# Warm-up matmuls on TensorE, a reordered first-tile transpose sequence, and products of the last tile on GpSimd in the reused one-hot buffer

A Trainium2 kernel in raw Bass, reviewed for correctness before it was run.

## The reference

~~~python
import numpy as np
import jax
import jax.numpy as jnp
def _softmax(x, axis=-1):
    return jax.nn.softmax(x, axis=axis)
def _gelu(x):
    return jax.nn.gelu(x, approximate=True)
def _silu(x):
    return jax.nn.silu(x)
def _sigmoid(x):
    return jax.nn.sigmoid(x)
def _layernorm(x, axis=-1, eps=1e-05):
    m = jnp.mean(x, axis=axis, keepdims=True)
    v = jnp.var(x, axis=axis, keepdims=True)
    return (x - m) / jnp.sqrt(v + eps)
def _scatter_add(tgt, idx, src, axis=0):
    return tgt.at[idx].add(src)
def _segment_sum(src, seg, n):
    return jax.ops.segment_sum(src, seg, n)
kernel_name = 'mk_dlrm_tower_d1_rec_r8_8823ed'
def setup_inputs(seed: int=0):
    np.random.seed(seed)
    _w = jnp.asarray
    def _rec_inputs():
        import jax
        import jax.numpy as jnp
        _tk = jax.random.key(seed)
        dense_ctx = jax.random.normal(jax.random.fold_in(_tk, 190), (2048, 16), jnp.float32)
        ids = jnp.stack([jax.random.randint(jax.random.fold_in(_tk, 200 + f), (2048,), 0, v, jnp.int32) for f, v in enumerate([12500, 1000, 1250, 1000, 1000, 12500, 1250, 125000, 125000, 12500, 12500, 1000, 1250, 125000, 1250, 125000, 1250, 125000, 1000, 1250, 1250, 1250, 1250, 1000, 1000, 1250, 12500, 125000, 12500, 125000, 125000, 125000])], axis=1)
        tbl_0 = 0.05 * jax.random.normal(jax.random.fold_in(_tk, 500 + 0), (12500, 16), jnp.float32)
        tbl_1 = 0.05 * jax.random.normal(jax.random.fold_in(_tk, 500 + 1), (1000, 16), jnp.float32)
        tbl_2 = 0.05 * jax.random.normal(jax.random.fold_in(_tk, 500 + 2), (1250, 16), jnp.float32)
        tbl_3 = 0.05 * jax.random.normal(jax.random.fold_in(_tk, 500 + 3), (1000, 16), jnp.float32)
        tbl_4 = 0.05 * jax.random.normal(jax.random.fold_in(_tk, 500 + 4), (1000, 16), jnp.float32)
        tbl_5 = 0.05 * jax.random.normal(jax.random.fold_in(_tk, 500 + 5), (12500, 16), jnp.float32)
        tbl_6 = 0.05 * jax.random.normal(jax.random.fold_in(_tk, 500 + 6), (1250, 16), jnp.float32)
        tbl_7 = 0.05 * jax.random.normal(jax.random.fold_in(_tk, 500 + 7), (125000, 16), jnp.float32)
        tbl_8 = 0.05 * jax.random.normal(jax.random.fold_in(_tk, 500 + 8), (125000, 16), jnp.float32)
        tbl_9 = 0.05 * jax.random.normal(jax.random.fold_in(_tk, 500 + 9), (12500, 16), jnp.float32)
        tbl_10 = 0.05 * jax.random.normal(jax.random.fold_in(_tk, 500 + 10), (12500, 16), jnp.float32)
        tbl_11 = 0.05 * jax.random.normal(jax.random.fold_in(_tk, 500 + 11), (1000, 16), jnp.float32)
        tbl_12 = 0.05 * jax.random.normal(jax.random.fold_in(_tk, 500 + 12), (1250, 16), jnp.float32)
        tbl_13 = 0.05 * jax.random.normal(jax.random.fold_in(_tk, 500 + 13), (125000, 16), jnp.float32)
        tbl_14 = 0.05 * jax.random.normal(jax.random.fold_in(_tk, 500 + 14), (1250, 16), jnp.float32)
        tbl_15 = 0.05 * jax.random.normal(jax.random.fold_in(_tk, 500 + 15), (125000, 16), jnp.float32)
        tbl_16 = 0.05 * jax.random.normal(jax.random.fold_in(_tk, 500 + 16), (1250, 16), jnp.float32)
        tbl_17 = 0.05 * jax.random.normal(jax.random.fold_in(_tk, 500 + 17), (125000, 16), jnp.float32)
        tbl_18 = 0.05 * jax.random.normal(jax.random.fold_in(_tk, 500 + 18), (1000, 16), jnp.float32)
        tbl_19 = 0.05 * jax.random.normal(jax.random.fold_in(_tk, 500 + 19), (1250, 16), jnp.float32)
        tbl_20 = 0.05 * jax.random.normal(jax.random.fold_in(_tk, 500 + 20), (1250, 16), jnp.float32)
        tbl_21 = 0.05 * jax.random.normal(jax.random.fold_in(_tk, 500 + 21), (1250, 16), jnp.float32)
        tbl_22 = 0.05 * jax.random.normal(jax.random.fold_in(_tk, 500 + 22), (1250, 16), jnp.float32)
        tbl_23 = 0.05 * jax.random.normal(jax.random.fold_in(_tk, 500 + 23), (1000, 16), jnp.float32)
        tbl_24 = 0.05 * jax.random.normal(jax.random.fold_in(_tk, 500 + 24), (1000, 16), jnp.float32)
        tbl_25 = 0.05 * jax.random.normal(jax.random.fold_in(_tk, 500 + 25), (1250, 16), jnp.float32)
        tbl_26 = 0.05 * jax.random.normal(jax.random.fold_in(_tk, 500 + 26), (12500, 16), jnp.float32)
        tbl_27 = 0.05 * jax.random.normal(jax.random.fold_in(_tk, 500 + 27), (125000, 16), jnp.float32)
        tbl_28 = 0.05 * jax.random.normal(jax.random.fold_in(_tk, 500 + 28), (12500, 16), jnp.float32)
        tbl_29 = 0.05 * jax.random.normal(jax.random.fold_in(_tk, 500 + 29), (125000, 16), jnp.float32)
        tbl_30 = 0.05 * jax.random.normal(jax.random.fold_in(_tk, 500 + 30), (125000, 16), jnp.float32)
        tbl_31 = 0.05 * jax.random.normal(jax.random.fold_in(_tk, 500 + 31), (125000, 16), jnp.float32)
        _rk = jax.random.fold_in(_tk, 7)
        W_top1 = 0.0441942 * jax.random.normal(jax.random.fold_in(_tk, 801), (512, 512), jnp.float32)
        W_top2 = 0.0441942 * jax.random.normal(jax.random.fold_in(_tk, 802), (512, 256), jnp.float32)
        W_top3 = 0.0625 * jax.random.normal(jax.random.fold_in(_tk, 803), (256, 1), jnp.float32)
        b_top1 = jnp.zeros((512,), jnp.float32)
        b_top2 = jnp.zeros((256,), jnp.float32)
        return (dense_ctx, ids, tbl_0, tbl_1, tbl_2, tbl_3, tbl_4, tbl_5, tbl_6, tbl_7, tbl_8, tbl_9, tbl_10, tbl_11, tbl_12, tbl_13, tbl_14, tbl_15, tbl_16, tbl_17, tbl_18, tbl_19, tbl_20, tbl_21, tbl_22, tbl_23, tbl_24, tbl_25, tbl_26, tbl_27, tbl_28, tbl_29, tbl_30, tbl_31, W_top1, b_top1, W_top2, b_top2, W_top3)
    dense_ctx, ids, tbl_0, tbl_1, tbl_2, tbl_3, tbl_4, tbl_5, tbl_6, tbl_7, tbl_8, tbl_9, tbl_10, tbl_11, tbl_12, tbl_13, tbl_14, tbl_15, tbl_16, tbl_17, tbl_18, tbl_19, tbl_20, tbl_21, tbl_22, tbl_23, tbl_24, tbl_25, tbl_26, tbl_27, tbl_28, tbl_29, tbl_30, tbl_31, W_top1, b_top1, W_top2, b_top2, W_top3 = _rec_inputs()
    def _L0_rec_setup():
        import jax, jax.numpy as jnp
        import numpy as np
        def _pair_indices(num_fields: int):
            row, col = ([], [])
            for i in range(num_fields - 1):
                for j in range(i + 1, num_fields):
                    row.append(i)
                    col.append(j)
            return (np.asarray(row, dtype=np.int32), np.asarray(col, dtype=np.int32))
        key = jax.random.key(seed)
        B, F, D = (2048, 32, 16)
        x = jax.random.normal(key, (B, F, D), dtype=jnp.float32)
        return {'x': x}
    _L0_rec_all = _L0_rec_setup()
    _L0_rec_in = {k: v for k, v in _L0_rec_all.items() if k in ()}
    del _L0_rec_all
    return {'dense_ctx': dense_ctx, 'ids': ids, 'tbl_0': tbl_0, 'tbl_1': tbl_1, 'tbl_2': tbl_2, 'tbl_3': tbl_3, 'tbl_4': tbl_4, 'tbl_5': tbl_5, 'tbl_6': tbl_6, 'tbl_7': tbl_7, 'tbl_8': tbl_8, 'tbl_9': tbl_9, 'tbl_10': tbl_10, 'tbl_11': tbl_11, 'tbl_12': tbl_12, 'tbl_13': tbl_13, 'tbl_14': tbl_14, 'tbl_15': tbl_15, 'tbl_16': tbl_16, 'tbl_17': tbl_17, 'tbl_18': tbl_18, 'tbl_19': tbl_19, 'tbl_20': tbl_20, 'tbl_21': tbl_21, 'tbl_22': tbl_22, 'tbl_23': tbl_23, 'tbl_24': tbl_24, 'tbl_25': tbl_25, 'tbl_26': tbl_26, 'tbl_27': tbl_27, 'tbl_28': tbl_28, 'tbl_29': tbl_29, 'tbl_30': tbl_30, 'tbl_31': tbl_31, 'W_top1': W_top1, 'b_top1': b_top1, 'W_top2': W_top2, 'b_top2': b_top2, 'W_top3': W_top3}
def reference(dense_ctx, ids, tbl_0, tbl_1, tbl_2, tbl_3, tbl_4, tbl_5, tbl_6, tbl_7, tbl_8, tbl_9, tbl_10, tbl_11, tbl_12, tbl_13, tbl_14, tbl_15, tbl_16, tbl_17, tbl_18, tbl_19, tbl_20, tbl_21, tbl_22, tbl_23, tbl_24, tbl_25, tbl_26, tbl_27, tbl_28, tbl_29, tbl_30, tbl_31, W_top1, b_top1, W_top2, b_top2, W_top3):
    import jax
    import jax.numpy as jnp
    def _L0_rec_ref(x):
        import jax, jax.numpy as jnp
        import numpy as np
        def _pair_indices(num_fields: int):
            row, col = ([], [])
            for i in range(num_fields - 1):
                for j in range(i + 1, num_fields):
                    row.append(i)
                    col.append(j)
            return (np.asarray(row, dtype=np.int32), np.asarray(col, dtype=np.int32))
        num_fields = x.shape[1]
        row, col = _pair_indices(num_fields)
        return jnp.sum(x[:, row, :] * x[:, col, :], axis=2)
    e = jnp.stack([tbl_0[ids[:, 0]], tbl_1[ids[:, 1]], tbl_2[ids[:, 2]], tbl_3[ids[:, 3]], tbl_4[ids[:, 4]], tbl_5[ids[:, 5]], tbl_6[ids[:, 6]], tbl_7[ids[:, 7]], tbl_8[ids[:, 8]], tbl_9[ids[:, 9]], tbl_10[ids[:, 10]], tbl_11[ids[:, 11]], tbl_12[ids[:, 12]], tbl_13[ids[:, 13]], tbl_14[ids[:, 14]], tbl_15[ids[:, 15]], tbl_16[ids[:, 16]], tbl_17[ids[:, 17]], tbl_18[ids[:, 18]], tbl_19[ids[:, 19]], tbl_20[ids[:, 20]], tbl_21[ids[:, 21]], tbl_22[ids[:, 22]], tbl_23[ids[:, 23]], tbl_24[ids[:, 24]], tbl_25[ids[:, 25]], tbl_26[ids[:, 26]], tbl_27[ids[:, 27]], tbl_28[ids[:, 28]], tbl_29[ids[:, 29]], tbl_30[ids[:, 30]], tbl_31[ids[:, 31]]], axis=1)
    z = _L0_rec_ref(e)
    z = z.reshape(z.shape[0], -1)
    h = jnp.concatenate([z, dense_ctx], axis=1)
    h = jnp.maximum(h @ W_top1 + b_top1, 0.0)
    h = jnp.maximum(h @ W_top2 + b_top2, 0.0)
    y = h @ W_top3
    return y
_drawn_inputs = setup_inputs
def setup_inputs(seed=0):
    import zlib
    import numpy as np
    out = dict(_drawn_inputs(seed))
    spreads = {'b_top1': (0.0, 0.1), 'b_top2': (0.0, 0.1)}
    factors = {'tbl_0': 5.13,
     'tbl_1': 4.794,
     'tbl_2': 4.543,
     'tbl_3': 4.594,
     'tbl_4': 3.864,
     'tbl_5': 4.949,
     'tbl_6': 4.526,
     'tbl_7': 4.033,
     'tbl_8': 4.548,
     'tbl_9': 4.489,
     'tbl_10': 4.592,
     'tbl_11': 4.315,
     'tbl_12': 4.014,
     'tbl_13': 4.257,
     'tbl_14': 4.562,
     'tbl_15': 4.513,
     'tbl_16': 4.159,
     'tbl_17': 4.793,
     'tbl_18': 4.109,
     'tbl_19': 4.501,
     'tbl_20': 4.148,
     'tbl_21': 4.351,
     'tbl_22': 4.544,
     'tbl_23': 4.689,
     'tbl_24': 4.824,
     'tbl_25': 4.17,
     'tbl_26': 4.571,
     'tbl_27': 4.422,
     'tbl_28': 4.644,
     'tbl_29': 4.452,
     'tbl_30': 4.512,
     'tbl_31': 5.047}
    for name, (base, spread) in spreads.items():
        noise = np.random.default_rng([zlib.crc32(name.encode()), seed]).standard_normal(out[name].shape)
        drawn = base * np.exp(spread * noise) if base else spread * noise
        out[name] = jnp.asarray(drawn.astype(out[name].dtype))
    for name, factor in factors.items():
        out[name] = (out[name] * factor).astype(out[name].dtype)
    return out
~~~

## The kernel before

This version passed the check below.

~~~python
from contextlib import ExitStack
import concourse.bass as bass
from concourse import mybir
P = 128
B, F, D = 2048, 32, 16
N_DENSE, H1, H2 = 16, 512, 256
N_PAIRS = F * (F - 1) // 2
TILES = B // P
HALF_TILES = TILES // 2
WRAP = F // 2
CHUNK = P // F
CHUNKS = (N_PAIRS + N_DENSE) // P
LAST = N_PAIRS - (CHUNKS - 1) * P
F32 = mybir.dt.float32
BF16 = mybir.dt.bfloat16
F16 = mybir.dt.float16
I32 = mybir.dt.int32
ALU = mybir.AluOpType
ACT = mybir.ActivationFunctionType
AX = mybir.AxisListType
VOCABS = [12500, 1000, 1250, 1000, 1000, 12500, 1250, 125000, 125000, 12500, 12500, 1000, 1250, 125000, 1250, 125000,
          1250, 125000, 1000, 1250, 1250, 1250, 1250, 1000, 1000, 1250, 12500, 125000, 12500, 125000, 125000, 125000]
SMALL = [f for f in range(F) if VOCABS[f] == 1250] + [f for f in range(F) if VOCABS[f] == 1000]
LARGE = [f for f in range(F) if f not in SMALL]
FIELDS = SMALL + LARGE
BUNDLES = [[WRAP]] + [list(range(i, i + 4)) for i in range(0, WRAP, 4)]
ALONE, FOUR = 0, 1
KIND = [FOUR if len(b) > 1 else ALONE for b in BUNDLES]
CANDS = [P // (len(b) * D) for b in BUNDLES]
WIDTH = [c * D for c in CANDS]
ROWS = 125
SLICES = [max(VOCABS[SMALL[i]] for i in b) // (c * ROWS) for b, c in zip(BUNDLES, CANDS)]
SHORT = [i for b, c, n in zip(BUNDLES, CANDS, SLICES) for i in b if VOCABS[SMALL[i]] < c * n * ROWS]
SHORT_BLOCK = 96
PARTS = 3
MOST = max(n * w for n, w in zip(SLICES, WIDTH))
HB = B // 2
UNITS = 2 * len(BUNDLES)
RING = 5
ID_PLACES = 3
IDS_PER_P = WRAP * B // P
SUM_COLS = 4 * D
def mlp_input_rows():
    rows = []
    for k in range(1, F // 2 + 1):
        for i in range(F if k < F // 2 else F // 2):
            a, b = sorted((FIELDS[i], FIELDS[(i + k) % F]))
            rows.append(a * (2 * F - a - 1) // 2 + b - a - 1)
    return rows + list(range(N_PAIRS, N_PAIRS + N_DENSE))
def dlrm_tower(nc, dense, ids, small_ids, ids_dram, tables, w1, b1, w2, b2, w3, out):
    with ExitStack() as ctx:
        def sb(name, shape, dt=F32):
            return ctx.enter_context(nc.sbuf_tensor(name, shape, dt))
        def sem(name):
            return ctx.enter_context(nc.semaphore(name))
        emb = sb("emb", [P, TILES, (F + WRAP) * D])
        idx = sb("idx", [P, TILES, F], I32)
        tab = sb("tab", [ROWS, len(SMALL), MOST])
        parts = sb("parts", [ROWS, 2, 4, PARTS, MOST], BF16)
        group_of_int = sb("group_of_int", [ROWS, len(BUNDLES), max(SLICES)], I32)
        group_of = sb("group_of", [ROWS, len(BUNDLES), max(SLICES)])
        cand_int = sb("cand_int", [P, 3], I32)
        cand_of = sb("cand_of", [P, 2])
        ids_flat = [sb("id_alone", [P, B // P], I32), sb("ids_of_four", [P, IDS_PER_P], I32)]
        ids_int = [sb("int_alone", [P, 2, B // P], I32), sb("ints_of_four", [P, 2, IDS_PER_P], I32)]
        ids_f16 = [sb("f16_alone", [P, 2, B // P], F16), sb("f16_of_four", [P, 2, IDS_PER_P], F16)]
        group_ids = sb("group_ids", [P, ID_PLACES, 4, HB], F16)
        cand_ids = sb("cand_ids", [P, 2, B], F16)
        onehot = sb("onehot", [ROWS, RING, 4, HB], BF16)
        sum_cands = sb("sum_cands", [P, 2, SUM_COLS])
        prod = sb("prod", [P, CHUNKS, P * D])
        picked = prod[:, 0, :]
        z_last = sb("z_last", [P, 2, P])
        zT = sb("zT", [P, 2, CHUNKS, P])
        h1T = sb("h1T", [P, H1 // P, P])
        h2T = sb("h2T", [P, H2 // P, P])
        y = sb("y", [1, B])
        w1_sb = sb("w1_sb", [P, CHUNKS, H1])
        w2_sb = sb("w2_sb", [P, H1 // P, H2])
        w3_sb = sb("w3_sb", [P, H2 // P])
        b1_sb = sb("b1_sb", [P, H1 // P])
        b2_sb = sb("b2_sb", [P, H2 // P])
        ident = sb("ident", [P, P])
        bank = ctx.enter_context(nc.psum_tensor("bank", [P, 8, 512], F32))
        Z_BANK, H1_BANK, H2_BANK, Y_BANK = 0, 2, 4, 6
        LOOK_BANK, SMALL_BANK = 2, 6
        ids_loaded = sem("ids_loaded")
        w_loaded = sem("w_loaded")
        dense_loaded = [sem(f"dense_loaded{i}") for i in range(2)]
        ident_zeroed = sem("ident_zeroed")
        ident_ready = sem("ident_ready")
        iotas_made = sem("iotas_made")
        cand_steps = sem("cand_steps")
        sum_cands_made = sem("sum_cands_made")
        tab_zeroed = sem("tab_zeroed")
        tab_loaded = [sem(f"tab_loaded{i}") for i in range(3)]
        ids_loaded_flat = [sem(f"ids_flat_loaded{i}") for i in range(2)]
        ids_split = sem("ids_split")
        ids_converted = sem("ids_converted")
        ids_stored = [sem(f"ids_stored{i}") for i in range(2)]
        groups_loaded = [sem(f"groups_loaded{i}") for i in range(ID_PLACES)]
        cands_loaded = [sem(f"cands_loaded{i}") for i in range(2)]
        first_part = sem("first_part")
        second_part = sem("second_part")
        rests = sem("rests")
        onehot_made = sem("onehot_made")
        looked = sem("looked")
        selected = sem("selected")
        summed = sem("summed")
        small_copied = sem("small_copied")
        gathered = [sem(f"gathered{i}") for i in range(2)]
        prod_ready = sem("prod_ready")
        turned = sem("turned")
        last_prod = sem("last_prod")
        first_last = sem("first_last")
        first_turned = sem("first_turned")
        z_last_ready = sem("z_last_ready")
        dense_placed = sem("dense_placed")
        z_copied = sem("z_copied")
        h1_ready = sem("h1_ready")
        h1_done = sem("h1_done")
        h2_ready = sem("h2_ready")
        h2_done = sem("h2_done")
        y_ready = sem("y_ready")
        y_copied = sem("y_copied")
        stored = sem("stored")
        dense_v = dense.rearrange("(t p) m -> p t m", p=P)
        def slices_before(u):
            return sum(SLICES[v // 2] for v in range(u))
        def tile_turned(t):
            return (CHUNKS - 1) * (t + 2)
        block = ctx.enter_context(nc.Block())
        def part_of(q, k):
            return parts[:, q % 2, 0:len(BUNDLES[q]), k, 0:SLICES[q] * WIDTH[q]]
        def load_tables(eng, q, loaded):
            for i in BUNDLES[q]:
                x = SLICES[q] * CANDS[q]
                rows = VOCABS[SMALL[i]] // x
                eng.dma_start(tab[0:rows, i, 0:x * D], tables[SMALL[i]].rearrange("(p x) d -> p (x d)", x=x)
                              ).then_inc(loaded, 16)
        @block.sync
        def _(sp):
            flat_ids = small_ids.rearrange("f b -> (f b)")
            for kind, part in ((ALONE, flat_ids[WRAP * B:]), (FOUR, flat_ids[0:WRAP * B])):
                sp.dma_start(ids_flat[kind][:], part.rearrange("(p n) -> p n", p=P)).then_inc(ids_loaded_flat[kind], 16)
            load_tables(sp, 1, tab_loaded[1])
            def store_ids(kind):
                for k in range(2):
                    fields = ids_dram[k, WRAP:WRAP + 1, :] if kind == ALONE else ids_dram[k, 0:WRAP, :]
                    sp.dma_start(fields.rearrange("f b -> (f b)").rearrange("(p n) -> p n", p=P),
                                 ids_f16[kind][:, k, :]).then_inc(ids_stored[kind], 16)
            def load_groups(u):
                b = BUNDLES[u // 2]
                h = u % 2
                sp.dma_start(group_ids[:, u % ID_PLACES, 0:len(b), :],
                             ids_dram[0:1, b[0]:b[-1] + 1, h * HB:(h + 1) * HB].to_broadcast([P, len(b), HB])
                             ).then_inc(groups_loaded[u % ID_PLACES], 16)
            def load_cands(q):
                for k, i in enumerate(BUNDLES[q]):
                    sp.dma_start(cand_ids[k * WIDTH[q]:(k + 1) * WIDTH[q], q % 2, :],
                                 ids_dram[1, i:i + 1, :].to_broadcast([WIDTH[q], B])
                                 ).then_inc(cands_loaded[q % 2], 16)
            sp.wait_ge(ids_converted, 1)
            store_ids(ALONE)
            sp.wait_ge(ids_converted, 2)
            store_ids(FOUR)
            sp.wait_ge(ids_stored[ALONE], 32)
            load_groups(0)
            load_groups(1)
            sp.wait_ge(ids_stored[FOUR], 32)
            load_groups(2)
            load_cands(0)
            sp.wait_ge(tab_zeroed, 1)
            load_tables(sp, 2, tab_loaded[2])
            sp.wait_ge(onehot_made, slices_before(1))
            load_groups(3)
            load_cands(1)
            for q in range(3, len(BUNDLES)):
                load_tables(sp, q, tab_loaded[2])
            sp.dma_start(w1_sb[:], w1.rearrange("(c p) n -> p c n", p=P)).then_inc(w_loaded, 16)
            for t in range(2):
                sp.dma_start(z_last[:, t, LAST:P], dense_v[:, t, :]).then_inc(dense_loaded[t], 16)
            sp.dma_start(w2_sb[:], w2.rearrange("(c p) n -> p c n", p=P)).then_inc(w_loaded, 16)
            sp.dma_start(w3_sb[:], w3).then_inc(w_loaded, 16)
            sp.dma_start(b1_sb[:], b1).then_inc(w_loaded, 16)
            sp.dma_start(b2_sb[:], b2).then_inc(w_loaded, 16)
            for u in range(4, UNITS):
                sp.wait_ge(onehot_made, slices_before(u - ID_PLACES + 1))
                load_groups(u)
                if u % 2 == 0:
                    sp.wait_ge(selected, u - 2)
                    load_cands(u // 2)
            with sp.Fori(1, TILES // 2) as j:
                for s in range(2):
                    sp.wait_ge(turned, tile_turned(2 * j + s - 2))
                    sp.dma_start(z_last[:, s, LAST:P], dense_v[:, bass.ds(2 * j + s, 1), :]
                                 ).then_inc(dense_loaded[s], 16)
            sp.wait_ge(y_copied, TILES)
            sp.dma_start(out.rearrange("b o -> o b"), y[:]).then_inc(stored, 16)
            sp.wait_ge(stored, 16)
        @block.gpsimd
        def _(pool):
            nc.gpsimd.memset(ident[:], 0.0).then_inc(ident_zeroed, 1)
            pool.wait_ge(ident_zeroed, 1)
            nc.gpsimd.affine_select(out=ident[:], in_=ident[:], compare_op=ALU.not_equal, fill=1.0, base=0,
                                    pattern=[[-1, P]], channel_multiplier=1).then_inc(ident_ready, 1)
            for q, n in enumerate(SLICES):
                nc.gpsimd.iota(group_of_int[:, q, :], pattern=[[1, max(SLICES)]], base=0, channel_multiplier=n
                               ).then_inc(iotas_made, 1)
            nc.gpsimd.iota(cand_int[:, 0:1], pattern=[[1, 1]], base=0, channel_multiplier=1).then_inc(iotas_made, 1)
            pool.wait_ge(ids_loaded, 16)
            def gather(t):
                s = t % 2
                if t >= 2:
                    pool.wait_ge(gathered[s], t // 2 * 16 * len(LARGE))
                for pos, f in enumerate(LARGE, len(SMALL)):
                    nc.gpsimd.indirect_dma_start(
                        emb[:, t, pos * D:(pos + 1) * D], None, tables[f],
                        bass.IndirectOffsetOnAxis(ap=idx[:, t, f:f + 1], axis=0)).then_inc(gathered[s], 16)
            for t in range(TILES):
                gather(t)
        @block.vector
        def _(dve):
            nc.vector.memset(y[:, 1:2], 0.0).then_inc(turned, CHUNKS - 1)
            nc.vector.memset(y[:, 2:3], 0.0).then_inc(z_copied, 2)
            nc.vector.memset(y[:, 3:4], 0.0).then_inc(h1_done, 2)
            nc.vector.memset(tab[SHORT_BLOCK:ROWS, SHORT[0]:SHORT[-1] + 1, :], 0.0).then_inc(tab_zeroed, 1)
            dve.wait_ge(iotas_made, len(BUNDLES) + 1)
            nc.vector.tensor_copy(group_of[:], group_of_int[:]).then_inc(cand_steps, 1)
            for kind in (ALONE, FOUR):
                nc.vector.tensor_scalar(cand_int[:, kind + 1:kind + 2], cand_int[:, 0:1], D.bit_length() - 1,
                                        CANDS[kind] - 1, ALU.logical_shift_right, ALU.bitwise_and
                                        ).then_inc(cand_steps, 1)
            dve.wait_ge(cand_steps, 3)
            nc.vector.tensor_copy(cand_of[:], cand_int[:, 1:3]).then_inc(cand_steps, 1)
            for kind in (ALONE, FOUR):
                dve.wait_ge(ids_loaded_flat[kind], 16)
                nc.vector.tensor_scalar(ids_int[kind][:, 0, :], ids_flat[kind][:], CANDS[kind].bit_length() - 1, None,
                                        ALU.logical_shift_right).then_inc(ids_split, 1)
                nc.vector.tensor_scalar(ids_int[kind][:, 1, :], ids_flat[kind][:], CANDS[kind] - 1, None,
                                        ALU.bitwise_and).then_inc(ids_split, 1)
                dve.wait_ge(ids_split, 2 * kind + 2)
                nc.vector.tensor_copy(ids_f16[kind][:], ids_int[kind][:]).then_inc(ids_converted, 1)
            dve.wait_ge(ident_ready, 1)
            for q in (0, 1):
                nc.vector.tensor_reduce(
                    sum_cands[:, q, 0:len(BUNDLES[q]) * D].rearrange("p (i d) -> p i d", d=D),
                    ident[:].rearrange("p (i c d) -> p i d c", d=D, c=CANDS[q]), AX.X, ALU.add
                    ).then_inc(sum_cands_made, 1)
            def tables_of(q):
                return tab[:, BUNDLES[q][0]:BUNDLES[q][-1] + 1, 0:SLICES[q] * WIDTH[q]]
            def rest_after_first(q):
                dve.wait_ge(first_part, q + 1)
                nc.vector.tensor_tensor(tables_of(q), tables_of(q), part_of(q, 0), ALU.subtract).then_inc(rests, 1)
            def third_part(q):
                dve.wait_ge(second_part, q + 1)
                nc.vector.tensor_tensor(part_of(q, 2), tables_of(q), part_of(q, 1), ALU.subtract).then_inc(rests, 1)
            def onehot_of(u, s):
                q = u // 2
                n = slices_before(u) + s
                if n >= RING:
                    dve.wait_ge(looked, n - RING + 1)
                nc.vector.tensor_scalar(onehot[:, n % RING, 0:len(BUNDLES[q]), :],
                                        group_ids[0:ROWS, u % ID_PLACES, 0:len(BUNDLES[q]), :],
                                        group_of[:, q, s:s + 1], None, ALU.is_equal).then_inc(onehot_made, 1)
            def select(u):
                q, h = u // 2, u % 2
                if q > 0:
                    dve.wait_ge(summed, u - 1)
                dve.wait_ge(cands_loaded[q % 2], 16 * sum(len(b) for b in BUNDLES[q % 2:q + 1:2]))
                dve.wait_ge(looked, slices_before(u + 1))
                nc.vector.scalar_tensor_tensor(
                    out=picked[:, h * HB:(h + 1) * HB].rearrange("p (g b) -> p g b", g=2),
                    in0=cand_ids[:, q % 2, h * HB:(h + 1) * HB].rearrange("p (g b) -> p g b", g=2),
                    scalar=cand_of[:, KIND[q]:KIND[q] + 1],
                    in1=bank[:, LOOK_BANK + 2 * h:LOOK_BANK + 2 * h + 2, :],
                    op0=ALU.is_equal, op1=ALU.mult).then_inc(selected, 1)
            for q in range(2):
                rest_after_first(q)
                third_part(q)
            dve.wait_ge(cand_steps, 4)
            for u in range(UNITS):
                dve.wait_ge(groups_loaded[u % ID_PLACES], 16 * (u // ID_PLACES + 1))
                n = SLICES[u // 2]
                for s in range(n):
                    if u > 0 and s == n - 1:
                        select(u - 1)
                    onehot_of(u, s)
                    if u > 2 and u % 2 == 1 and u // 2 + 1 < len(BUNDLES):
                        if s == 1:
                            rest_after_first(u // 2 + 1)
                        if s == 3:
                            third_part(u // 2 + 1)
            select(UNITS - 1)
            def products(t, c):
                k0 = 1 + c * CHUNK
                ks = CHUNK if c < CHUNKS - 1 else CHUNK - 1
                e = emb[:, bass.ds(t, 1), 0:F * D].to_broadcast([P, ks, F * D])
                w = emb[:, bass.ds(t, 1), k0 * D:(k0 + F) * D].to_broadcast([P, ks, F * D])
                shifted = bass.AP(tensor=w.tensor, offset=w.offset, ap=[w.ap[0], [D, ks], w.ap[2]])
                return nc.vector.tensor_tensor(
                    prod[:, c, 0:ks * F * D].rearrange("p (k x) -> p k x", k=ks), e, shifted, ALU.mult)
            def last_products(t):
                products(t, CHUNKS - 1)
                half_way = (CHUNK - 1) * F * D
                return nc.vector.tensor_tensor(
                    prod[:, CHUNKS - 1, half_way:LAST * D],
                    emb[:, bass.ds(t, 1), 0:F * D // 2].rearrange("p a x -> p (a x)"),
                    emb[:, bass.ds(t, 1), F * D // 2:F * D].rearrange("p a x -> p (a x)"), ALU.mult)
            def sum_of(out, c, pairs):
                return nc.vector.tensor_reduce(out, prod[:, c, 0:pairs * D].rearrange("p (a d) -> p a d", d=D),
                                               AX.X, ALU.add)
            def tile(t, place, lands):
                dve.wait_ge(gathered[place], lands * 16 * len(LARGE))
                last_products(t).then_inc(last_prod, 1)
                dve.wait_ge(turned, 3 * t + 1)
                products(t, 0).then_inc(prod_ready, 1)
                dve.wait_ge(last_prod, t)
                sum_of(z_last[:, place, 0:LAST], CHUNKS - 1, LAST).then_inc(z_last_ready, 1)
                for c in (1, 2):
                    dve.wait_ge(turned, 3 * t + c + 1)
                    products(t, c).then_inc(prod_ready, 1)
                dve.wait_ge(z_last_ready, t)
            dve.wait_ge(dense_loaded[0], 16)
            dense_pairs = prod[:, CHUNKS - 1, :].rearrange("p (a d) -> p a d", d=D)[:, LAST:P, 0]
            nc.vector.tensor_copy(dense_pairs, z_last[:, 0, LAST:P]).then_inc(dense_placed, 1)
            dve.wait_ge(small_copied, UNITS - 1)
            dve.wait_ge(gathered[0], 16 * len(LARGE))
            last_products(0).then_inc(first_last, 1)
            dve.wait_ge(summed, UNITS)
            for c in range(CHUNKS - 1):
                dve.wait_ge(turned, c + 1)
                products(0, c).then_inc(prod_ready, 1)
            dve.wait_ge(small_copied, UNITS)
            dve.wait_ge(first_turned, 1)
            with dve.Fori(0, TILES // 2 - 1) as j:
                tile(2 * j + 1, 1, j + 1)
                tile(2 * j + 2, 0, j + 2)
            tile(TILES - 1, 1, TILES // 2)
        @block.tensor
        def _(pe):
            def sum_chunk(t, s, c):
                pe.wait_ge(prod_ready, 3 * t + c + 1)
                v = prod[:, c, :].rearrange("p (a d) -> p d a", d=D)
                for d in range(D):
                    mm = nc.tensor.matmul(bank[:, Z_BANK + s % 2, c * P:(c + 1) * P], v[:, d, :], ident[:],
                                          start=(d == 0), stop=(d == D - 1), is_transpose=True)
                mm.then_inc(turned, 1)
            def sum_first_last():
                pe.wait_ge(first_last, 1)
                pe.wait_ge(dense_placed, 1)
                v = prod[:, CHUNKS - 1, :].rearrange("p (a d) -> p d a", d=D)
                for d in range(D):
                    n = P if d == 0 else LAST
                    mm = nc.tensor.matmul(bank[0:n, Z_BANK, (CHUNKS - 1) * P:], v[:, d, 0:n], ident[:],
                                          start=(d == 0), stop=(d == D - 1), is_transpose=True)
                mm.then_inc(first_turned, 1)
            def turn_last(t, s):
                pe.wait_ge(z_last_ready, t)
                pe.wait_ge(dense_loaded[s % 2], (t - s % 2) * 8 + 16)
                c = CHUNKS - 1
                nc.tensor.matmul(bank[:, Z_BANK + s % 2, c * P:(c + 1) * P], z_last[:, s % 2, :], ident[:],
                                 start=True, stop=True, is_transpose=True)
            def layer1(t, place, n):
                pe.wait_ge(h1_done, 4 * t + n + 1)
                for c in range(CHUNKS):
                    mm = nc.tensor.matmul(bank[:, H1_BANK + n % 2, 0:P], w1_sb[:, c, n * P:(n + 1) * P],
                                          zT[:, place, c, :], start=(c == 0), stop=(c == CHUNKS - 1))
                mm.then_inc(h1_ready, 1)
            def layer2(t, m):
                if m == 0:
                    pe.wait_ge(h1_done, 4 * t + 4 + 2)
                for c in range(H1 // P):
                    mm = nc.tensor.matmul(bank[:, H2_BANK + m, 0:P], w2_sb[:, c, m * P:(m + 1) * P],
                                          h1T[:, c, :], start=(c == 0), stop=(c == H1 // P - 1))
                mm.then_inc(h2_ready, 1)
            def layer3(t):
                pe.wait_ge(h2_done, 2 * t + 2)
                for c in range(H2 // P):
                    mm = nc.tensor.matmul(bank[0:1, Y_BANK, 0:P], w3_sb[:, c:c + 1],
                                          h2T[:, c, :], start=(c == 0), stop=(c == H2 // P - 1))
                mm.then_inc(y_ready, 1)
            def tile(t, place):
                pe.wait_ge(z_copied, t + 1)
                sum_chunk(t, place, 0)
                pe.wait_ge(z_copied, t + 2)
                layer1(t - 1, 1 - place, 0)
                layer1(t - 1, 1 - place, 1)
                turn_last(t, place)
                layer1(t - 1, 1 - place, 2)
                layer1(t - 1, 1 - place, 3)
                sum_chunk(t, place, 1)
                layer2(t - 1, 0)
                layer2(t - 1, 1)
                sum_chunk(t, place, 2)
                layer3(t - 1)
            def look_up(u):
                q, h = u // 2, u % 2
                n = SLICES[q]
                between = {0: [], 1: [], 2: [0, 1]}.get(u, [u - 1])
                sums = [(v, t) for v in between for t in range(HALF_TILES)]
                step = 0
                pe.wait_ge(rests, 2 * q + 2)
                if q > 0:
                    pe.wait_ge(selected, u - 1)
                for s in range(n):
                    place = (slices_before(u) + s) % RING
                    pe.wait_ge(onehot_made, slices_before(u) + s + 1)
                    for k in range(PARTS):
                        for g in range(2):
                            for i in range(len(BUNDLES[q])):
                                mm = nc.tensor.matmul(
                                    bank[i * WIDTH[q]:(i + 1) * WIDTH[q], LOOK_BANK + 2 * h + g, :],
                                    parts[:, q % 2, i, k, s * WIDTH[q]:(s + 1) * WIDTH[q]],
                                    onehot[:, place, i, g * 512:(g + 1) * 512],
                                    start=(s == 0 and k == 0), stop=(s == n - 1 and k == PARTS - 1))
                            if (k, g) == (PARTS - 1, 1):
                                mm.then_inc(looked, 1)
                            at = step - 7 if len(between) > 1 else (step - 7) // 2 if step % 2 else -1
                            if 0 <= at < len(sums):
                                sum_candidates(*sums[at])
                            step += 1
            def sum_candidates(u, t):
                q, h = u // 2, u % 2
                if t == 0:
                    pe.wait_ge(selected, u + 1)
                    if q > 0:
                        pe.wait_ge(small_copied, u - 1)
                n = len(BUNDLES[q]) * D
                sums = nc.tensor.matmul(bank[:, SMALL_BANK + h, t * SUM_COLS:t * SUM_COLS + n],
                                        picked[:, bass.ts(h * HALF_TILES + t, P)],
                                        sum_cands[:, KIND[q], 0:n], start=True, stop=True)
                if t == HALF_TILES - 1:
                    sums.then_inc(summed, 1)
            pe.wait_ge(sum_cands_made, 2)
            for u in range(UNITS):
                look_up(u)
            for t in range(HALF_TILES):
                sum_candidates(UNITS - 1, t)
            pe.wait_ge(ident_ready, 1)
            for c in range(CHUNKS - 1):
                sum_chunk(0, 0, c)
            sum_first_last()
            pe.wait_ge(w_loaded, 80)
            with pe.Fori(0, TILES // 2 - 1) as j:
                tile(2 * j + 1, 1)
                tile(2 * j + 2, 0)
            tile(TILES - 1, 1)
            pe.wait_ge(z_copied, TILES + 2)
            for n in range(H1 // P):
                layer1(TILES - 1, 1, n)
            for m in range(H2 // P):
                layer2(TILES - 1, m)
            layer3(TILES - 1)
        @block.scalar
        def _(act):
            def copy_z(t, place):
                act.wait_ge(turned, tile_turned(t))
                nc.scalar.copy(zT[:, place, :, :],
                               bank[:, Z_BANK + place, :].rearrange("p (c b) -> p c b", c=CHUNKS)
                               ).then_inc(z_copied, 1)
            def relu1(t, n):
                act.wait_ge(h1_ready, 4 * t + n + 1)
                nc.scalar.activation(h1T[:, n, :], bank[:, H1_BANK + n % 2, 0:P], ACT.Relu,
                                     bias=b1_sb[:, n:n + 1]).then_inc(h1_done, 1)
            def relu2(t, m):
                act.wait_ge(h2_ready, 2 * t + m + 1)
                nc.scalar.activation(h2T[:, m, :], bank[:, H2_BANK + m, 0:P], ACT.Relu,
                                     bias=b2_sb[:, m:m + 1]).then_inc(h2_done, 1)
            def copy_y(t):
                act.wait_ge(y_ready, t + 1)
                act.nop(nofuse=True)
                nc.scalar.copy(y[0:1, bass.ts(t, P)], bank[0:1, Y_BANK, 0:P]).then_inc(y_copied, 1)
            def tile(t, place):
                for n in range(H1 // P):
                    relu1(t - 1, n)
                for m in range(H2 // P):
                    relu2(t - 1, m)
                copy_z(t, place)
                copy_y(t - 1)
            def tables_of(q):
                return tab[:, BUNDLES[q][0]:BUNDLES[q][-1] + 1, 0:SLICES[q] * WIDTH[q]]
            def first(q):
                nc.scalar.copy(part_of(q, 0), tables_of(q)).then_inc(first_part, 1)
            def second(q):
                act.wait_ge(rests, 2 * q + 1)
                nc.scalar.copy(part_of(q, 1), tables_of(q)).then_inc(second_part, 1)
            def small_to_emb(u):
                q, h = u // 2, u % 2
                act.wait_ge(summed, u + 1)
                n = len(BUNDLES[q]) * D
                for pos in [BUNDLES[q][0]] + ([F + BUNDLES[q][0]] if KIND[q] == FOUR else []):
                    c = nc.scalar.copy(
                        emb[:, h * HALF_TILES:(h + 1) * HALF_TILES, pos * D:pos * D + n],
                        bank[:, SMALL_BANK + h, :].rearrange("p (t x) -> p t x", x=SUM_COLS)[:, :, 0:n])
                c.then_inc(small_copied, 1)
            act.dma_start(idx[:], ids.rearrange("(t p) f -> p t f", p=P)).then_inc(ids_loaded, 16)
            load_tables(act, 0, tab_loaded[0])
            act.wait_ge(tab_loaded[0], 16)
            first(0)
            second(0)
            act.wait_ge(tab_loaded[1], 16 * 4)
            first(1)
            second(1)
            for q in range(len(BUNDLES)):
                small_to_emb(2 * q)
                if q + 2 < len(BUNDLES):
                    if q == 0:
                        act.wait_ge(tab_loaded[2], 16 * 12)
                    act.wait_ge(looked, slices_before(2 * q + 2))
                    first(q + 2)
                small_to_emb(2 * q + 1)
                if q + 2 < len(BUNDLES):
                    second(q + 2)
            act.wait_ge(w_loaded, 80)
            act.wait_ge(first_turned, 1)
            copy_z(0, 0)
            with act.Fori(0, TILES // 2 - 1) as j:
                tile(2 * j + 1, 1)
                tile(2 * j + 2, 0)
            tile(TILES - 1, 1)
            for n in range(H1 // P):
                relu1(TILES - 1, n)
            for m in range(H2 // P):
                relu2(TILES - 1, m)
            copy_y(TILES - 1)
def kernel(**inputs):
    import numpy as np
    import concourse.bacc as bacc
    from concourse.bass_utils import run_bass_kernel_spmd
    nc = bacc.Bacc("TRN2", target_bir_lowering=False, num_devices=1)
    arrays = {}
    def given(name, a):
        a = np.ascontiguousarray(a)
        arrays[name] = a
        return nc.dram_tensor(name, a.shape, mybir.dt.from_np(a.dtype), kind="ExternalInput").ap()
    tables = [given(f"tbl_{f}", inputs[f"tbl_{f}"]) for f in range(F)]
    assert [inputs[f"tbl_{f}"].shape[0] for f in range(F)] == VOCABS
    small_ids = np.asarray(inputs["ids"]).T[SMALL]
    args = dict(small_ids=given("small_ids", small_ids), dense=given("dense", inputs["dense_ctx"]), ids=given("ids", inputs["ids"]),
                tables=tables)
    args["w1"] = given("w1", np.asarray(inputs["W_top1"])[mlp_input_rows()])
    args["w2"] = given("w2", inputs["W_top2"])
    for short, name in (("b1", "b_top1"), ("b2", "b_top2"), ("w3", "W_top3")):
        args[short] = given(short, np.asarray(inputs[name]).reshape(-1, P).T)
    args["ids_dram"] = nc.dram_tensor("small_ids_f16", (2, len(SMALL), B), F16, kind="Internal").ap()
    out = nc.dram_tensor("y_out", (B, 1), F32, kind="ExternalOutput").ap()
    dlrm_tower(nc, out=out, **args)
    r = run_bass_kernel_spmd(nc, [arrays], core_ids=[0])
    return r.results[0]["y_out"]
~~~

## The change

The change keeps TensorE busy before and between the first look-ups with identity matmuls into an idle PSUM bank, so that its clock is released earlier. It moves `sum_first_last()` ahead of the three `sum_chunk(0, 0, c)` calls, because the vector engine finishes the last chunk of tile 0 first. It widens the one-hot ring to 128 partitions and views it as float32. Once the look-ups are over, GpSimd can then use it to compute two chunks of products for tile 15.

~~~diff
--- before.py
+++ after.py
@@ -38,8 +38,9 @@
 UNITS = 2 * len(BUNDLES)
 RING = 5
 ID_PLACES = 3
 IDS_PER_P = WRAP * B // P
+WARM_UP = (22, 22)
 SUM_COLS = 4 * D
 def mlp_input_rows():
     rows = []
     for k in range(1, F // 2 + 1):
@@ -65,9 +66,11 @@
         ids_int = [sb("int_alone", [P, 2, B // P], I32), sb("ints_of_four", [P, 2, IDS_PER_P], I32)]
         ids_f16 = [sb("f16_alone", [P, 2, B // P], F16), sb("f16_of_four", [P, 2, IDS_PER_P], F16)]
         group_ids = sb("group_ids", [P, ID_PLACES, 4, HB], F16)
         cand_ids = sb("cand_ids", [P, 2, B], F16)
-        onehot = sb("onehot", [ROWS, RING, 4, HB], BF16)
+        onehot_all = sb("onehot", [P, RING, 4, HB], BF16)
+        onehot=onehot_all[0:ROWS]
+        late_prod = onehot_all[:].rearrange("p r i b -> p (r i b)").bitcast(F32).rearrange("p (c x) -> p c x", x=P * D)
         sum_cands = sb("sum_cands", [P, 2, SUM_COLS])
         prod = sb("prod", [P, CHUNKS, P * D])
         picked = prod[:, 0, :]
         z_last = sb("z_last", [P, 2, P])
@@ -218,8 +221,15 @@
                         emb[:, t, pos * D:(pos + 1) * D], None, tables[f],
                         bass.IndirectOffsetOnAxis(ap=idx[:, t, f:f + 1], axis=0)).then_inc(gathered[s], 16)
             for t in range(TILES):
                 gather(t)
+            pool.wait_ge(gathered[1], TILES // 2 * 16 * len(LARGE))
+            late = nc
+            pool.wait_ge(looked, slices_before(UNITS))
+            e = emb[:, 15, 0:F * D]
+            lv = late_prod
+            nc.gpsimd.tensor_tensor(lv[:, 0, :].rearrange("p (k x) -> p k x", k=4), emb[:, 15:16, 0:F * D].to_broadcast([P, 4, F * D]), emb[:, 15:16, 0:F * D].to_broadcast([P, 4, F * D]), ALU.mult)
+            nc.gpsimd.tensor_tensor(lv[:, 1, :].rearrange("p (k x) -> p k x", k=4), emb[:, 15:16, 0:F * D].to_broadcast([P, 4, F * D]), emb[:, 15:16, 0:F * D].to_broadcast([P, 4, F * D]), ALU.mult)
         @block.vector
         def _(dve):
             nc.vector.memset(y[:, 1:2], 0.0).then_inc(turned, CHUNKS - 1)
             nc.vector.memset(y[:, 2:3], 0.0).then_inc(z_copied, 2)
@@ -431,17 +441,24 @@
                                         picked[:, bass.ts(h * HALF_TILES + t, P)],
                                         sum_cands[:, KIND[q], 0:n], start=True, stop=True)
                 if t == HALF_TILES - 1:
                     sums.then_inc(summed, 1)
+            def warm_up(times):
+                for _ in range(times):
+                    nc.tensor.matmul(bank[:, Z_BANK, 0:P], ident[:], ident[:], start=True, stop=True)
+            pe.wait_ge(ident_ready, 1)
+            warm_up(WARM_UP[0])
+            look_up(0)
+            look_up(1)
+            warm_up(WARM_UP[1])
             pe.wait_ge(sum_cands_made, 2)
-            for u in range(UNITS):
+            for u in range(2, UNITS):
                 look_up(u)
             for t in range(HALF_TILES):
                 sum_candidates(UNITS - 1, t)
-            pe.wait_ge(ident_ready, 1)
+            sum_first_last()
             for c in range(CHUNKS - 1):
                 sum_chunk(0, 0, c)
-            sum_first_last()
             pe.wait_ge(w_loaded, 80)
             with pe.Fori(0, TILES // 2 - 1) as j:
                 tile(2 * j + 1, 1)
                 tile(2 * j + 2, 0)
~~~

## The check

The check is the build for the chip, then a run in the instruction-level simulator with its race detector on. The run must end, and the outputs must be finite and agree with the reference within bounds. The ways it can end:

A. it passes
B. a data race: two accesses to the same memory (SBUF, PSUM or DRAM) that nothing orders, a PSUM bank conflict among them
C. a semaphore race: a wait that different increments can meet, or an increment or clear that is not ordered with a wait and can change what the wait sees
D. deadlock or hang: instructions wait on each other for ever, whether the build finds the cycle, the simulator stops, or the run times out
E. NaN or inf turns up in an output or on the way
F. wrong values: finite, but they differ from the reference by more than the check allows
G. a read of memory that was never written or still holds another tile's data, or an access out of bounds
H. the build refuses the kernel: no space, an operand or instruction that the hardware rules do not allow, or a check of the builder such as low-precision accumulation
I. the chip stops the program with an error

## The review, before the run

**Late products on GpSimd, reads of `emb` (least trusted).** Both new `nc.gpsimd.tensor_tensor` instructions read `emb[:, 15:16, 0:F * D]`, which is positions 0 to 31 of tile 15. Two writers fill that range.

- Positions 17 to 31 come from the gathers. `pool.wait_ge(gathered[1], TILES // 2 * 16 * len(LARGE))` asks for 8·16·15 = 1920. The eight odd tiles give exactly that, so this half is ordered.
- Positions 0 to 16 are written by ScalarE in `small_to_emb(u)`. Tile 15 is in half h = 1, so the odd units write it. Unit 9 writes positions 12 to 15 and unit 7 writes positions 8 to 11.

The only other new wait is `pool.wait_ge(looked, slices_before(UNITS))`. SLICES is [1, 5, 5, 5, 4], so it waits for 40. The 40th increment comes from the last matmul of `look_up(9)`.

`small_to_emb(9)` waits for `summed` ≥ 10. That increment is made by `sum_candidates(UNITS - 1, t)`, which TensorE issues after `look_up(9)`. So `looked` = 40 is reached before ScalarE may even start that copy.

Unit 7 is not ordered either. Up to the 40th increment, TensorE's strongest wait on `small_copied` is `u - 1` = 7, in `sum_candidates(8, 0)`. That covers units 0 to 6. The route through `rests` (`first_part` and `second_part` reaching 5) ends at `second(4)`, after `small_to_emb(5)`.

GpSimd never waits on `small_copied`. The vector engine does, with `dve.wait_ge(small_copied, UNITS)`, before it reads the second half of the batch. The 240 gathers probably make GpSimd arrive late, so the bytes may well be there in time. That is timing, not ordering.

**Late products, writes to `late_prod`.** 5·4·1024 bf16 values are 10240 float32 values, or five rows of 2048. Rows 0 and 1 are ring slots 0 and 1. `looked` = 40 follows TensorE's last read of the ring, and TensorE had waited for `onehot_made` = 40, so the vector engine's writes are ordered too. Nothing reads `late_prod`, so its values cannot reach `y`. The two outputs are disjoint. Shapes agree at [128, 4, 512]. Both operands are in SBUF, which GpSimd may use. The SBUF allocation already reserved 128 partitions, so it does not grow.

**Warm-up matmuls.** They read `ident` after `pe.wait_ge(ident_ready, 1)` and write bank 0, columns 0 to 127, with start and stop set. Look-ups use banks 2 to 5 and candidate sums use 6 and 7. ScalarE first reads bank 0 in `copy_z(0, 0)`, after later groups have restarted it. Safe.

**`sum_cands_made` moved.** `look_up(0)` and `look_up(1)` have an empty `between`, so the first use of `sum_cands` is in `look_up(2)`, after the wait. Safe.

**`sum_first_last` first.** It needs `dense_placed` and `first_last`. The vector engine issues both before `products(0, c)`, and behind `select(UNITS - 1)` their waits are `dense_loaded[0]` and `gathered[0]`, which DMAs raise, and `small_copied` ≥ 9. That needs `summed` ≥ 9, which `look_up(9)` supplies. No cycle.

In bank 0 the groups are each closed before the next starts. A later start clears written-bits but not the finished data in columns 384 to 511.

`copy_z(0, 0)` waits both for `first_turned` and for `turned` ≥ 6 (3 from the memset, 3 from the chunks), so the exchange loses no ordering. `products(1, 0)` still waits for `turned` ≥ 4, and `last_products(1)` is still behind `first_turned`.

**Loops, semaphores, numerics.** The loop bodies are unchanged. No semaphore gained an incrementer. The path to the output computes the same numbers.

**Remaining doubts.** The size-changing `bitcast` could be refused by the builder. If GpSimd ran early, it would read unwritten NaN bytes of `emb`.

Chances: A 15%, B 73%, C 1%, D 2%, E 1%, F 1%, G 3%, H 4%, I 0%.

Forecast: B.

## The result

The version failed with a data race.

~~~text
RaceCondition: Single-core race (core 0)
READ(emb) without proper synchronization with prior op WRITE(emb) which is Activation instruction #25, but this READ is only synchronized with Activation instructions through #24.
Prior Instruction I-2851 : ACT TensorCopy wait:S[summed]>=8 out=[dt.float32@emb_set+6272:[[12288, 128], [768, 8], [1, 64]]] in=[dt.float32@bank_set+3584:[[4096, 128], [1, 512]]] 
Current Instruction I-903 :  PL TensorTensor wait:S[looked]>=40 out=[dt.float32@onehot_set:[[10240, 128], [1, 2048]]] in=[dt.float32@emb_set+11520:[[12288, 128], [0, 4], [1, 512]], dt.float32@emb_set+11520:[[12288, 128], [0, 4], [1, 512]]] op=AluOpType.mult 
~~~

## The repair

A later version passed the same check. Against the failing version:

~~~diff
--- before.py
+++ after.py
@@ -39,7 +39,7 @@
 RING = 5
 ID_PLACES = 3
 IDS_PER_P = WRAP * B // P
-WARM_UP = (22, 22)
+WARM_UP = (22, 9)
 SUM_COLS = 4 * D
 def mlp_input_rows():
     rows = []
@@ -130,6 +130,8 @@
         dense_v = dense.rearrange("(t p) m -> p t m", p=P)
         def slices_before(u):
             return sum(SLICES[v // 2] for v in range(u))
+        def look_bank(u):
+            return Z_BANK if u == 0 else LOOK_BANK + 2 * (u % 2)
         def tile_turned(t):
             return (CHUNKS - 1) * (t + 2)
         block = ctx.enter_context(nc.Block())
@@ -223,9 +225,8 @@
             for t in range(TILES):
                 gather(t)
             pool.wait_ge(gathered[1], TILES // 2 * 16 * len(LARGE))
-            late = nc
             pool.wait_ge(looked, slices_before(UNITS))
-            e = emb[:, 15, 0:F * D]
+            pool.wait_ge(small_copied, UNITS)
             lv = late_prod
             nc.gpsimd.tensor_tensor(lv[:, 0, :].rearrange("p (k x) -> p k x", k=4), emb[:, 15:16, 0:F * D].to_broadcast([P, 4, F * D]), emb[:, 15:16, 0:F * D].to_broadcast([P, 4, F * D]), ALU.mult)
             nc.gpsimd.tensor_tensor(lv[:, 1, :].rearrange("p (k x) -> p k x", k=4), emb[:, 15:16, 0:F * D].to_broadcast([P, 4, F * D]), emb[:, 15:16, 0:F * D].to_broadcast([P, 4, F * D]), ALU.mult)
@@ -283,7 +284,7 @@
                     out=picked[:, h * HB:(h + 1) * HB].rearrange("p (g b) -> p g b", g=2),
                     in0=cand_ids[:, q % 2, h * HB:(h + 1) * HB].rearrange("p (g b) -> p g b", g=2),
                     scalar=cand_of[:, KIND[q]:KIND[q] + 1],
-                    in1=bank[:, LOOK_BANK + 2 * h:LOOK_BANK + 2 * h + 2, :],
+                    in1=bank[:, look_bank(u):look_bank(u) + 2, :],
                     op0=ALU.is_equal, op1=ALU.mult).then_inc(selected, 1)
             for q in range(2):
                 rest_after_first(q)
@@ -293,8 +294,10 @@
                 dve.wait_ge(groups_loaded[u % ID_PLACES], 16 * (u // ID_PLACES + 1))
                 n = SLICES[u // 2]
                 for s in range(n):
-                    if u > 0 and s == n - 1:
+                    if u > 2 and s == n - 1:
                         select(u - 1)
+                    if u == 2 and s >= n - 2:
+                        select(s - (n - 2))
                     onehot_of(u, s)
                     if u > 2 and u % 2 == 1 and u // 2 + 1 < len(BUNDLES):
                         if s == 1:
@@ -411,7 +414,7 @@
                 sums = [(v, t) for v in between for t in range(HALF_TILES)]
                 step = 0
                 pe.wait_ge(rests, 2 * q + 2)
-                if q > 0:
+                if u > 2:
                     pe.wait_ge(selected, u - 1)
                 for s in range(n):
                     place = (slices_before(u) + s) % RING
@@ -420,7 +423,7 @@
                         for g in range(2):
                             for i in range(len(BUNDLES[q])):
                                 mm = nc.tensor.matmul(
-                                    bank[i * WIDTH[q]:(i + 1) * WIDTH[q], LOOK_BANK + 2 * h + g, :],
+                                    bank[i * WIDTH[q]:(i + 1) * WIDTH[q], look_bank(u) + g, :],
                                     parts[:, q % 2, i, k, s * WIDTH[q]:(s + 1) * WIDTH[q]],
                                     onehot[:, place, i, g * 512:(g + 1) * 512],
                                     start=(s == 0 and k == 0), stop=(s == n - 1 and k == PARTS - 1))
@@ -444,7 +447,7 @@
                     sums.then_inc(summed, 1)
             def warm_up(times):
                 for _ in range(times):
-                    nc.tensor.matmul(bank[:, Z_BANK, 0:P], ident[:], ident[:], start=True, stop=True)
+                    nc.tensor.matmul(bank[:, LOOK_BANK, 0:P], ident[:], ident[:], start=True, stop=True)
             pe.wait_ge(ident_ready, 1)
             warm_up(WARM_UP[0])
             look_up(0)
@@ -511,8 +514,8 @@
                         emb[:, h * HALF_TILES:(h + 1) * HALF_TILES, pos * D:pos * D + n],
                         bank[:, SMALL_BANK + h, :].rearrange("p (t x) -> p t x", x=SUM_COLS)[:, :, 0:n])
                 c.then_inc(small_copied, 1)
+            load_tables(act, 0, tab_loaded[0])
             act.dma_start(idx[:], ids.rearrange("(t p) f -> p t f", p=P)).then_inc(ids_loaded, 16)
-            load_tables(act, 0, tab_loaded[0])
             act.wait_ge(tab_loaded[0], 16)
             first(0)
             second(0)
~~~

## Which parts matter

Each of these was run through the same check:

- only the part of the repair at lines 42 to 42 (from `WARM_UP = (22, 22)`) of the failing version: failed with a data race, as before
- only the part of the repair at lines 133 to 228 (from `def tile_turned(t):`) of the failing version: passed the check
- only the part of the repair at lines 296 to 414 (from `if u > 0 and s == n - 1:`) of the failing version: failed with a data race ("PsumBankConflict: PSUM bank conflict (core 0): PE WRITE(bank) and the earlier DVE READ(bank) both use PSUM bank 2, partitions 0-31, and nothing orders them: the earlier instruction is DVE instruction #26 and engine PE is only synchronized with DVE instructions through #23. Two engines may not access one 2048-byte PSUM bank within the same 32-partition quadrant at the same time, reads included and whether or not their bytes overlap (here partitions 0-127 on DVE and 0-31 on PE): the bank is one single-ported RAM per partition and the hardware does not arbi")
- only the part of the repair at lines 447 to 515 (from `nc.tensor.matmul(bank[:, Z_BANK, 0:P], ident[:], ident[:], start=True,`) of the failing version: failed with a data race, as before

## Why

**Fault.** The change adds two GpSimd instructions that multiply `emb[:, 15:16, 0:F * D]` by itself. It places only two new waits before them: `pool.wait_ge(gathered[1], TILES // 2 * 16 * len(LARGE))` and `pool.wait_ge(looked, slices_before(UNITS))`. The first covers positions 17 to 31, which the gathers fill. Positions 0 to 16 of tile 15 come from ScalarE in `small_to_emb`, and no wait on the GpSimd queue names ScalarE's `small_copied`.

**Decoding the message.** One tile of `emb` holds 48·16 = 768 values per partition.

- The read at `emb_set+11520` starts at 15·768, which is tile 15. Its output starts at `onehot_set`, so it is the first of the two products.
- The write at `emb_set+6272` is 8·768 + 128: tile 8, position 8. It covers eight tiles of 64 values, so it reaches tile 15, columns 128 to 191. With `wait:S[summed]>=8` it is the first copy of `small_to_emb(7)`.

**Arithmetic.** SLICES is [1, 5, 5, 5, 4], so `looked` ≥ 40 means the last matmul of `look_up(9)`. Before that matmul, TensorE's strongest wait on ScalarE's copies is `pe.wait_ge(small_copied, u - 1)` in `sum_candidates(8, 0)`, with the value 7. That covers units 0 to 6. Counting ScalarE's two `dma_start` calls and its copies in code order, unit 6 ends at #24 and unit 7's first copy is #25. This matches "only synchronized with Activation instructions through #24".

Unit 9 is unordered for the same reason. Its copies wait for `summed` ≥ 10, which TensorE signals only after `look_up(9)`. The message names only unit 7.

**Repair.** The part at lines 133 to 228 passes alone. It holds `def look_bank(u)`, which nothing in that part calls, the removal of two unused assignments (`late = nc` and `e = emb[:, 15, 0:F * D]`), and `pool.wait_ge(small_copied, UNITS)`. Only the wait emits anything for an engine.

`small_copied` rises once per unit, on the unit's last copy, and reaches 10 after unit 9. ScalarE runs its copies in order, so all ten units are covered. This is a real cure: it is the wait that the vector engine already makes before it uses the second half of the batch.

**The rest.** `WARM_UP` alone fails as before. So does the part with the warm-up bank and the order of the table load.

The part at lines 296 to 414 alone fails with a different race, a conflict in PSUM bank 2. It delays the select of unit 0 into unit 2's slices and drops TensorE's wait on `selected` for unit 2. Without the uses of `look_bank(u)`, unit 2 still writes the bank that unit 0's select reads. That run says nothing about `emb`. These lines belong to a separate rearrangement of the look-up banks.

**Not settled.** The wait as a single added line was not run. The lines that call `look_bank(u)` were not run by themselves. Whether unit 9's copy would also have been reported is not shown.

## On a chip

By the code, the final output would not suffer, because nothing reads `late_prod`; an early read would only put wrong products into a dead buffer. The missing order itself is real: the Trainium skill's page "Trainium Architecture — The Big Picture" says that engines synchronise only through semaphores and that unsynchronised access to the same memory is a hazard, so a consumer of `late_prod` could get wrong values. Whether GpSimd would ever arrive early enough on a chip is not shown.

## The review in hindsight

The review chose B and named the cause. The deciding step was to split the range that GpSimd reads by writer. Positions 17 to 31 were closed with 8·16·15 = 1920, and positions 0 to 16 were then traced to `small_to_emb`.

It did not stop at the absence of a direct wait. It followed the indirect routes to ScalarE and found that "TensorE's strongest wait on `small_copied` is `u - 1` = 7, in `sum_candidates(8, 0)`. That covers units 0 to 6." The tool's border between #24 and #25 is the same border, and unit 7 is the write it named. The review also checked the longer route through `rests` and showed that it ends earlier, at `second(4)`.

It was right to set aside the likely lateness of GpSimd behind its gathers as "timing, not ordering". The moved `sum_first_last()`, the warm-up matmuls and the moved wait on `sum_cands_made`, which it called safe, stayed in the run of the single part that passed. Its doubt about the `bitcast` was not borne out, since the kernel built and ran.

## What to carry to other kernels

When work is added on another engine, list every writer of the bytes it reads and find a wait for each one; a buffer filled partly by DMA and partly by a compute engine needs an order against both. A semaphore from a stage further up, such as the matmuls whose results are later copied, does not say that the copies have finished. Follow the indirect routes to their exact count, because they may cover all units but the last few. Output that nothing reads does not excuse its inputs from being ordered.
